# A change to a kernel

A Trainium2 kernel in raw Bass. Each change is traced through the code before it is run; then its result is given, and at the end why.

## The inputs

From the reference program:

~~~python
kernel_name = 'mk_xattn_ffn_d1_seqx_r8_b68cb5'
~~~

The reference program's inputs, by name, type and shape:

~~~text
x: float32 [8, 256, 128]
ctx_1024: float32 [8, 256, 128]
L0_xattn_W_Q: float32 [128, 128]
L0_xattn_W_K: float32 [128, 128]
L0_xattn_W_V: float32 [128, 128]
L0_xattn_W_O: float32 [128, 128]
L0_ffn_Wr: float32 [128, 8]
L0_ffn_br: float32 [8]
L0_ffn_W1: float32 [8, 128, 256]
L0_ffn_b1: float32 [8, 256]
L0_ffn_W2: float32 [8, 256, 128]
L0_ffn_b2: float32 [8, 128]
~~~

## The kernel

This version passes the check below. Parts that the changes do not touch are left out, as marked.

~~~python
from contextlib import ExitStack
import concourse.bass as bass
from concourse import mybir
F32 = mybir.dt.float32
F32R = mybir.dt.float32r
U32 = mybir.dt.uint32
I32 = mybir.dt.int32
ALU = mybir.AluOpType
ACT = mybir.ActivationFunctionType
AX = mybir.AxisListType
P = 128
EPS = 1e-5
def build(nc, x, ctx_t, w_attn, wr, br, w1, b1_t, w2, b2, out):
    B, S, D = x.shape
    H, DH = 8, D // 8
    E, HID = w1.shape[0], w1.shape[2]
    TT = S // P
    NT = B * TT
    HC = HID // P
    PAIRS = H // 2
    UNITS = TT * TT
    HQ = H * P
# ... lines 23 to 33 stand in the diff
        def ps(name, shape, dt=F32):
            return stack.enter_context(nc.psum_tensor(name, shape, dt))
        def sem(name):
            return stack.enter_context(nc.semaphore(name))
        ident = sb("ident", [P, P])
        neg_ident = sb("neg_ident", [P, P], F32R)
        iota8_u = sb("iota8_u", [P, E], U32)
        neg_half = sb("neg_half", [P, NT])
        minus_one = sb("minus_one", [P, NT])
# ... lines 43 to 53 left out
        x_all = sb("x_all", [P, NT, D])
        ctxT = sb("ctxT", [P, B, S])
        ln1_stats = sb("ln1_stats", [P, NT, 6])
        ln1_mv = sb("ln1_mv", [P, NT, 2])
        ln1_var = sb("ln1_var", [P, NT])
        ln1_rstd = sb("ln1_rstd", [P, NT])
        ln1_neg = sb("ln1_neg", [P, NT])
        ln1_off = sb("ln1_off", [P, NT])
        xn = sb("xn", [P, 3, TT, D])
        xnT = sb("xnT", [P, S])
        q_parts = sb("q_parts", [P, 2, S], F32R)
        k_parts = sb("k_parts", [P, 2, S], F32R)
        k_stack = sb("k_stack", [P, 2, PAIRS, S], F32R)
        q_stack = sb("q_stack", [P, 2, PAIRS, 2, S], F32R)
        v_pad = sb("v_pad", [P, 4, TT, H, 32])
        q_scratch = nc.dram_tensor("q_scratch", (2, P, 2, S), F32, kind="Internal").ap()
        k_scratch = nc.dram_tensor("k_scratch", (2, 2, P, 2, S), F32, kind="Internal").ap()
        shift_m = sb("shift_m", [P, 2, P], F32R)
        e_sb = sb("e_sb", [P, UNITS, HQ])
        half_sum = sb("half_sum", [P, HQ // 2])
        quarter_sum = sb("quarter_sum", [P, HQ // 4])
# ... lines 75 to 81 stand in the diff
        ln2_mv = sb("ln2_mv", [P, TT, 2])
        ln2_var = sb("ln2_var", [P, TT])
        ln2_rstd = sb("ln2_rstd", [P, TT])
        ln2_neg = sb("ln2_neg", [P, TT])
        ln2_off = sb("ln2_off", [P, TT])
        x1n = sb("x1n", [P, TT, D])
        x1T_hi = sb("x1T_hi", [P, 2, S], F32R)
        x1T_lo = sb("x1T_lo", [P, 2, S], F32R)
# ... lines 90 to 99 left out
        gatesT = sb("gatesT", [E, S])
        hT = sb("hT", [P, 2, HC, S])
# ... lines 102 to 104 left out
        h_ps = ps("h_ps", [P, HC * S])
        y_ps = ps("y_ps", [P, 2, BANK])
        misc_ps = ps("misc_ps", [P, BANK])
# ... lines 108 to 116 left out
        ln1_step, ln1_var_made, ln1_rstd_made, ln1_off_step, ln1_off_made, xn_made = (
            sem("ln1_step"), sem("ln1_var_made"), sem("ln1_rstd_made"), sem("ln1_off_step"), sem("ln1_off_made"),
            sem("xn_made"))
        xnT_done, xnT_taken = sem("xnT_done"), sem("xnT_taken")
        q_done, q_hi_made, q_lo_made = sem("q_done"), sem("q_hi_made"), sem("q_lo_made")
        k_done, k_hi_made, k_lo_made = sem("k_done"), sem("k_hi_made"), sem("k_lo_made")
        q_spilled, k_spilled, k_spilled2 = sem("q_spilled"), sem("k_spilled"), sem("k_spilled2")
        k_stack_in, q_stack_in = [sem("k_stack_in0"), sem("k_stack_in1")], [sem("q_stack_in0"), sem("q_stack_in1")]
        v_done, v_taken = sem("v_done"), sem("v_taken")
# ... lines 126 to 129 left out
        av_done, heads_taken, wo_done, x1_made = (
            sem("av_done"), sem("heads_taken"), sem("wo_done"), sem("x1_made"))
        ln2_step, ln2_var_made, ln2_neg_made, ln2_rstd_made, ln2_off_made, x1n_made = (
            sem("ln2_step"), sem("ln2_var_made"), sem("ln2_neg_made"), sem("ln2_rstd_made"), sem("ln2_off_made"),
            sem("x1n_made"))
        x1T_done, x1T_hi_made, x1T_lo_made = sem("x1T_done"), sem("x1T_hi_made"), sem("x1T_lo_made")
        logits_done, logits_made, router_step, gap_made, gap_exp_made, gates_made = (
            sem("logits_done"), sem("logits_made"), sem("router_step"), sem("gap_made"), sem("gap_exp_made"),
            sem("gates_made"))
        gatesT_done, gatesT_taken, b2_done, b2_added = (
            sem("gatesT_done"), sem("gatesT_taken"), sem("b2_done"), sem("b2_added"))
        h_done, relu_made, y_done, gated = sem("h_done"), sem("relu_made"), sem("y_done"), sem("gated")
        stored = [sem("stored0"), sem("stored1")]
        ROUTER_STEPS = 7
        def wait(eng, semaphore, n):
            if n > 0:
# ... lines 146 to 160 stand in the diff
            def spill_k(b):
                sp.wait_ge(k_hi_made, b + 1)
                sp.wait_ge(k_lo_made, b + 1)
                for part, spilled in enumerate((k_spilled, k_spilled2)):
                    src = k_parts[:, part, :].bitcast(F32).unsqueeze(1).to_broadcast([P, 2, S])
                    sp.dma_start(k_scratch[b % 2, part], src).then_inc(spilled, 16)
            def spill_q(b):
                sp.wait_ge(q_hi_made, b + 1)
                sp.wait_ge(q_lo_made, b + 1)
                sp.dma_start(q_scratch[b % 2], q_parts[:].bitcast(F32)).then_inc(q_spilled, 16)
            def load_k_stack(b):
                sp.wait_ge(k_spilled, 16 * (b + 1))
                sp.wait_ge(k_spilled2, 16 * (b + 1))
                wait(sp, scores_done, UNITS * (b - 1))
                for copy in range(2):
                    src = k_scratch[b % 2, copy].rearrange("(j r) c s -> (r c) j s", r=2 * DH)
                    sp.dma_start(k_stack[64 * copy:64 * copy + 64, b % 2, :, :].bitcast(F32),
                                 src).then_inc(k_stack_in[b % 2], 16)
            def load_q_stack(b):
                sp.wait_ge(q_spilled, 16 * (b + 1))
                wait(sp, scores_done, UNITS * (b - 1))
                if b < 2:
                    sp.wait_ge(q_zeroed[b], 1)
                src = q_scratch[b % 2].rearrange("(j o d) c s -> o (d c) j s", o=2, d=DH)
                for copy in range(2):
                    for odd in range(2):
                        row = 64 * copy + 32 * odd
                        sp.dma_start(q_stack[row:row + 32, b % 2, :, odd, :].bitcast(F32),
                                     src[odd]).then_inc(q_stack_in[b % 2], 16)
# ... lines 190 to 212 stand in the diff
            spill_k(0)
            spill_q(0)
            load_k_stack(0)
            load_q_stack(0)
            spill_k(1)
            spill_q(1)
# ... lines 219 to 282 stand in the diff
                                          w_qkvo[:, 2, :], start=True, stop=True)
                mm.then_inc(v_done, 1)
            def scores(b, u):
                n, kt, qt = UNITS * b + u, u // TT, u % TT
# ... lines 287 to 289 left out
                wait(pe, exp_made, n - 1)
                for j in range(PAIRS):
                    mm = nc.tensor.matmul(
                        score_ps[:, u % 2, 2 * j * P:(2 * j + 2) * P], k_stack[:, b % 2, j, kt * P:(kt + 1) * P],
                        q_stack[:, b % 2, j, :, qt * P:(qt + 1) * P], start=(j % 2 == 0), stop=True,
                        skip_group_check=True)
                mm.then_inc(scores_done, 1)
            def subtract_max(b, u):
                pe.wait_ge(max_made, UNITS * b + u + 1)
                m4 = shift_m[:, u % 2, :].unsqueeze(1).to_broadcast([P, BANK // P, P])
                for half in range(2):
                    mm = nc.tensor.matmul(score_ps[:, u % 2, half * BANK:(half + 1) * BANK], neg_ident[:], m4,
                                          start=False, stop=True, skip_group_check=True)
                mm.then_inc(shifted, 1)
            def attend_values(b):
                pe.wait_ge(attn_made, UNITS * (b + 1))
                pe.wait_ge(v_taken, min(b + 3, B))
                wait(pe, gatesT_taken, b)
                for odd in range(2):
                    for kt in range(TT):
# ... lines 310 to 316 stand in the diff
                pe.wait_ge(heads_taken, b + 1)
                for t in range(TT):
                    mm = nc.tensor.matmul(misc_ps[:, t * P:(t + 1) * P], headsT[:, t * P:(t + 1) * P],
                                          w_qkvo[:, 3, :], start=True, stop=True)
                mm.then_inc(wo_done, 1)
            def transpose_gates(b):
                pe.wait_ge(gates_made, b + 1)
                pe.wait_ge(v_taken, min(b + 4, B))
# ... lines 325 to 345 stand in the diff
                if roomy(j):
                    pe.wait_ge(exp_made, UNITS * B)
                    pe.wait_ge(relu_made, j - 1 if roomy(j - 1) else j)
                else:
                    wait(pe, relu_made, j)
                for c in range(HC):
                    for k, (w, xt) in enumerate(((w1_lo, x1T_hi), (w1_hi, x1T_lo), (w1_hi, x1T_hi))):
# ... lines 353 to 360 stand in the diff
                wait(pe, gated, j - 1)
                for t in range(TT):
                    for c in range(HC):
# ... lines 364 to 413 stand in the diff
                act.wait_ge(done, b + 1)
                nc.scalar.activation(dst, src, ACT.Copy).then_inc(made, 1)
            def normalise(dst, src, off, rstd, t):
                return nc.scalar.activation(dst, src, ACT.Identity, bias=off[:, t:t + 1], scale=rstd[:, t:t + 1])
            def make_xn(b):
                act.wait_ge(ln1_off_made, 1 if b == 2 else 2)
                wait(act, xnT_done, b - 2)
                for t in range(TT * b, TT * b + TT):
                    op = normalise(xn[:, b % 3, t - TT * b, :], x_all[:, t, :], ln1_off, ln1_rstd, t)
                op.then_inc(xn_made, 1)
            def make_x1n(b):
                act.wait_ge(ln2_off_made, b + 1)
                wait(act, x1T_done, b)
# ... lines 427 to 445 stand in the diff
                wait(act, av_done, b - 3)
                if b == 0:
                    act.wait_ge(v_zeroed, 1)
                dst = v_pad[:, b % 4].rearrange("p k (j o) (a d) -> p (k j) (o a) d", o=2, d=DH)[:, :, 0:4:3, :]
                take(dst, misc_ps[:, S:2 * S].rearrange("p (n o d) -> p n o d", o=2, d=DH), v_done, b, v_taken)
            def exponentiate(b, u):
                n = UNITS * b + u
                act.wait_ge(shifted, n + 1)
                wait(act, attn_made, n - 3)
                nc.scalar.activation(e_sb[:, u, :], score_ps[:, u % 2, :], ACT.Exp, scale=SCALE).then_inc(exp_made, 1)
            def invert_sum(b, u):
                n = UNITS * b + u
                act.wait_ge(sum_made, n + 1)
                nc.scalar.activation(log_sum[:, u, :], e_sum[:, u, :], ACT.Ln).then_inc(log_made, 1)
                act.wait_ge(log_made, n + 1)
                nc.scalar.activation(e_rcp[:, u, :], log_sum[:, u, :], ACT.Exp, scale=-1.0).then_inc(rcp_made, 1)
            def take_heads(b):
                wait(act, wo_done, b)
                take(headsT[:], misc_ps[:, 0:S], av_done, b, heads_taken)
            def take_gatesT(b):
                wait(act, b2_done, b)
                take(gatesT[:], misc_ps[0:E, 0:S], gatesT_done, b, gatesT_taken)
# ... lines 468 to 475 stand in the diff
                    op = nc.scalar.activation(hT[:, j % 2, c, :], hidden(j)[:, c * S:(c + 1) * S], ACT.Relu,
                                              bias=b1_sb[:, e * HC + c:e * HC + c + 1])
                op.then_inc(relu_made, 1)
            def split_w1(e):
# ... lines 480 to 521 stand in the diff
            act.dma_start(x_all[:, TT:2 * TT, :], x_rows[:, TT:2 * TT, :]).then_inc(x1_in, 16)
            act.dma_start(ctxT[:, 1, :], ctx_t[1]).then_inc(ctx_in[1], 16)
            act.dma_start(ctxT[:, 2, :], ctx_t[2]).then_inc(ctx_in[2], 16)
            act.dma_start(x_all[:, 2 * TT:NT, :], x_rows[:, 2 * TT:NT, :]).then_inc(x_in, 16)
            act.dma_start(wr_sb[:], wr).then_inc(small_in, 16)
# ... lines 527 to 544 stand in the diff
                for t in range(lo, hi):
                    op = nc.vector.bn_stats(ln1_stats[:, t, :], x_all[:, t, :])
                op.then_inc(ln1_step, 1)
                dve.wait_ge(ln1_step, 2 * at + 1)
                for t in range(lo, hi):
                    op = nc.vector.bn_aggr(ln1_mv[:, t, :], ln1_stats[:, t, :])
                op.then_inc(ln1_step, 1)
                dve.wait_ge(ln1_step, 2 * at + 2)
                nc.vector.tensor_scalar(ln1_var[:, lo:hi], ln1_mv[:, lo:hi, 1], EPS, None, ALU.add).then_inc(ln1_var_made, 1)
            def ln1_end(b, at):
                dve.wait_ge(ln1_rstd_made, at + 1)
                for t in range(TT * b, TT * b + TT):
                    op = nc.vector.tensor_scalar(xn[:, b % 3, t - TT * b, :], x_all[:, t, :], ln1_mv[:, t, 0:1], ln1_rstd[:, t:t + 1],
                                                 ALU.subtract, ALU.mult)
                op.then_inc(xn_made, 1)
# ... lines 560 to 565 stand in the diff
            def ln2(b):
                dve.wait_ge(x1_made, b + 1)
# ... lines 568 to 570 left out
                dve.wait_ge(ln2_step, 2 * b + 1)
                for t in range(TT):
# ... lines 573 to 579 stand in the diff
                dve.wait_ge(hi_made, b + 1)
                nc.vector.tensor_tensor(dst, misc_ps[:, half * S:(half + 1) * S], hi.bitcast(F32), ALU.subtract).then_inc(made, 1)
            def q_lo(b):
                low_part(q_parts[:, 1, :], 0, q_parts[:, 0, :], q_hi_made, b, q_lo_made)
            def k_lo(b):
                wait(dve, k_spilled2, 16 * b)
                low_part(k_parts[:, 1, :], 1, k_parts[:, 0, :], k_hi_made, b, k_lo_made)
            def x1T_low(b):
                wait(dve, h_done, E * (b - 1))
                low_part(x1T_lo[:, b % 2, :], 1, x1T_hi[:, b % 2, :], x1T_hi_made, b, x1T_lo_made)
            def head_max(b, u):
                dve.wait_ge(scores_done, UNITS * b + u + 1)
                nc.vector.tensor_reduce(shift_m[:, u % 2, :], score_ps[:, u % 2, :].rearrange("p (h q) -> p q h", h=H),
                                        AX.X, ALU.max).then_inc(max_made, 1)
            def normalize(b, u):
# ... lines 595 to 609 stand in the diff
                at = ROUTER_STEPS * b
                dve.wait_ge(logits_made, b + 1)
# ... lines 612 to 614 left out
                dve.wait_ge(router_step, at + 1)
# ... lines 616 to 619 left out
                dve.wait_ge(router_step, at + 2)
# ... lines 621 to 623 left out
            def make_gates(b):
                at = ROUTER_STEPS * b + 3
                dve.wait_ge(gap_exp_made, b + 1)
                nc.vector.tensor_scalar(gap_exp1[:], gap_exp[:], 1.0, None, ALU.add).then_inc(router_step, 1)
                dve.wait_ge(router_step, at + 1)
                nc.vector.reciprocal(gate_of[:, 0, :], gap_exp1[:]).then_inc(router_step, 1)
                dve.wait_ge(router_step, at + 2)
                nc.vector.tensor_tensor(gate_of[:, 1, :], gate_of[:, 0, :], gap_exp[:], ALU.mult).then_inc(router_step, 1)
                dve.wait_ge(router_step, at + 3)
                nc.vector.tensor_tensor(gated_onehot[:], onehot[:], gate_of[:].unsqueeze(3).to_broadcast([P, 2, TT, E]),
# ... lines 634 to 641 stand in the diff
                    dve.wait_ge(gates_made, b + 1)
                if e == B2_AFTER + 1:
                    dve.wait_ge(b2_added, b + 1)
                if e == E - 1:
                    wait(dve, stored[b % 2], 16 * (b // 2))
# ... lines 647 to 653 left out
            def add_b2(b):
                dve.wait_ge(b2_done, b + 1)
# ... lines 656 to 688 stand in the diff
            ln1_end(0, 0)
            k_lo(0)
            q_lo(0)
            dve.wait_ge(ident_made, 1)
            nc.vector.tensor_scalar(neg_ident[:], ident[:], -1.0, None, ALU.mult).then_inc(neg_ident_made, 1)
            dve.wait_ge(x1_in, 16)
            ln1(TT, 2 * TT, 1)
            ln1_end(1, 1)
            k_lo(1)
            nc.vector.memset(v_pad[:], 0.0).then_inc(v_zeroed, 1)
# ... lines 699 to 713 stand in the diff
                pool.wait_ge(ln1_var_made, at + 1)
                nc.gpsimd.tensor_tensor(ln1_rstd[:, lo:hi], ln1_var[:, lo:hi], neg_half[:, lo:hi],
                                        ALU.pow).then_inc(ln1_rstd_made, 1)
            def ln1_rest(lo, hi, at):
                ln1_rstd_of(lo, hi, at)
                nc.gpsimd.tensor_tensor(ln1_neg[:, lo:hi], ln1_mv[:, lo:hi, 0], minus_one[:, lo:hi],
                                        ALU.mult).then_inc(ln1_off_step, 1)
                pool.wait_ge(ln1_off_step, at - 1)
                pool.wait_ge(ln1_rstd_made, at + 1)
                nc.gpsimd.tensor_tensor(ln1_off[:, lo:hi], ln1_neg[:, lo:hi], ln1_rstd[:, lo:hi],
                                        ALU.mult).then_inc(ln1_off_made, 1)
            def head_sum(b, u):
                n = UNITS * b + u
# ... lines 727 to 735 left out
            def ln2_end(b):
                pool.wait_ge(ln2_var_made, b + 1)
                wait(pool, x1n_made, b)
# ... lines 739 to 741 left out
                nc.gpsimd.tensor_tensor(ln2_off[:], ln2_neg[:], ln2_rstd[:], ALU.mult).then_inc(ln2_off_made, 1)
            def split_w1(e):
# ... lines 744 to 757 stand in the diff
            pool.wait_ge(ident_zeroed, 1)
            nc.gpsimd.affine_select(out=ident[:], in_=ident[:], compare_op=ALU.not_equal, fill=1.0, base=0,
                                    pattern=[[-1, P]], channel_multiplier=1).then_inc(ident_made, 1)
            pool.wait_ge(neg_half_made, 2)
            ln1_rstd_of(0, TT, 0)
            ln1_rstd_of(TT, 2 * TT, 1)
# ... lines 764 to 772 stand in the diff
    import concourse.bacc as bacc
    from concourse.bass_utils import run_bass_kernel_spmd
    E, HID = L0_ffn_b1.shape
# ... lines 776 to 798 left out
~~~

## The check

Each version is built for the chip and then run in the instruction-level simulator with its race detector on. The run must end, and the outputs must be finite and agree with the reference within bounds. A version can fail by a data race, a semaphore race, a deadlock, NaN or inf, wrong values, a read of memory that it has not written, or a refusal by the build. The simulator fills memory that was never written with NaN and refuses most reads of bytes that still belong to an earlier tile. The race detector takes semaphore waits and drains, with what follows from them, as order. Queue order serves between TensorE's matmuls and transposes, except in the row-tile case below; on another engine it does not order a compute instruction's write after an earlier compute instruction's read, whatever the distance. It also counts as data races, when nothing orders them, two engines on one PSUM bank and 32-partition quadrant, reads included; two matmuls from different row tiles of one tiling mode into one bank and quadrant; and two Pool instructions in which different Q7 cores both read or both write the same 16 partitions, the cores being counted from each operand's start partition. A wait on an engine's compute instruction covers its earlier compute instructions. Most reads of SBUF or PSUM bytes last written under another tensor's name are refused, padding included.

## Change 1, to the kernel above

~~~diff
--- before.py
+++ after.py
@@ -23,11 +23,8 @@
     BANK = 512
     SCALE = float(DH) ** -0.5
     assert D == P and S == 256 and UNITS == 4 and HC == 2 and E == 8
-    SLOTS = 2 * UNITS
-    UP_AT, DOWN_AT, ACC_AT = SLOTS + 6, SLOTS + 7, SLOTS + 8
+    PERIODS = B + 5
     B2_AFTER = 2
-    TURNS = SLOTS * B + ACC_AT
-    SPLIT_AT = 2
     with ExitStack() as stack:
         def sb(name, shape, dt=F32):
             return stack.enter_context(nc.sbuf_tensor(name, shape, dt))
@@ -75,7 +72,7 @@
         e_sum = sb("e_sum", [P, UNITS, P])
         log_sum = sb("log_sum", [P, UNITS, P])
         e_rcp = sb("e_rcp", [P, UNITS, P])
-        attn = sb("attn", [P, TT, H, S])
+        attn = sb("attn", [P, 2, TT, H, S])
         headsT = sb("headsT", [P, S])
         x1 = sb("x1", [P, TT, D])
         ln2_stats = sb("ln2_stats", [P, TT, 6])
@@ -146,15 +143,10 @@
                 eng.wait_ge(semaphore, n)
         def there(b):
             return 0 <= b < B
-        def expert_at(m, at):
-            return m - at if 0 <= m - at < E * B else None
         def roomy(j):
-            return j + UP_AT >= SLOTS * B
+            return j >= E * (B - 1) - 2
         def hidden(j):
             return score_ps[:, 0, 0:HC * S] if roomy(j) and j % 2 else h_ps[:]
-        def roles(m):
-            i, s = divmod(m, SLOTS)
-            return i, s, i - 1, i - 2, i + 2
         block = stack.enter_context(nc.Block())
         @block.sync
         def _(sp):
@@ -190,23 +182,19 @@
             def store(b):
                 sp.wait_ge(gated, E * (b + 1))
                 sp.dma_start(out[b].rearrange("(t p) d -> p t d", p=P), y_out[:, b % 2]).then_inc(stored[b % 2], 16)
-            def turn(m):
-                i, s, f, g, coming = roles(m)
-                if m == 0:
+            def period(i):
+                if i == 2:
                     sp.dma_start(w1_sb[:], w1.rearrange("e d h -> d e h")).then_inc(w1_in, 16)
-                if m == 6:
+                if there(i - 5):
+                    store(i - 5)
+                if 2 <= i - 1 < B:
+                    spill_q(i - 1)
+                    load_q_stack(i - 1)
+                if i == 2:
                     sp.dma_start(w2_sb[:], w2.rearrange("e (c p) d -> p (e c) d", p=P)).then_inc(w2_in, 16)
-                if coming < B:
-                    if s == 3:
-                        spill_k(coming)
-                    elif s == 4:
-                        load_k_stack(coming)
-                    elif s == 6:
-                        spill_q(coming)
-                    elif s == 7:
-                        load_q_stack(coming)
-                if s == 7 and there(g):
-                    store(g)
+                if i < B:
+                    spill_k(i)
+                    load_k_stack(i)
             x_rows = x.rearrange("b (t p) d -> p (b t) d", p=P)
             sp.dma_start(x_all[:, 0:TT, :], x_rows[:, 0:TT, :]).then_inc(x0_in, 16)
             sp.dma_start(ctxT[:, 0, :], ctx_t[0]).then_inc(ctx_in[0], 16)
@@ -219,64 +207,56 @@
             load_k_stack(1)
             load_q_stack(1)
             sp.dma_start(ctxT[:, 3:B, :], ctx_t[3:B].rearrange("b d s -> d b s")).then_inc(ctx_rest_in, 16)
-            for m in range(TURNS):
-                turn(m)
+            for i in range(2, PERIODS):
+                period(i)
             for k in range(2):
                 sp.wait_ge(stored[k], 16 * len(range(k, B, 2)))
         @block.tensor
         def _(pe):
-            def project_k(b, f):
+            def project_k(b):
                 pe.wait_ge(ctx_in[b] if b < 3 else ctx_rest_in, 16)
                 if b == 1:
-                    pe.wait_ge(q_hi_made, 1)
                     pe.wait_ge(q_lo_made, 1)
-                if b > 1:
-                    pe.wait_ge(v_taken, b)
-                    wait(pe, heads_taken, f + 1)
+                elif b == 2:
+                    pe.wait_ge(v_taken, 2)
+                elif b > 2:
+                    pe.wait_ge(x1_made, b - 2)
                 nc.tensor.matmul(misc_ps[:, S:2 * S], w_qkvo[:, 1, :], ctxT[:, b, :], start=True, stop=True).then_inc(k_done, 1)
-            def transpose_tokens(b, f, g):
-                if there(b):
-                    pe.wait_ge(xn_made, b + 1)
-                    pe.wait_ge(k_hi_made, b + 1)
+            def transpose_xn(b):
+                pe.wait_ge(xn_made, b + 1)
+                if b >= 4:
+                    pe.wait_ge(b2_added, b - 3)
+                else:
                     pe.wait_ge(k_lo_made, b + 1)
-                if there(f):
-                    pe.wait_ge(x1_made, f + 1)
-                    pe.wait_ge(x1n_made, f + 1)
-                if there(g):
-                    pe.wait_ge(b2_added, g + 1)
-                if there(b):
-                    for t in range(TT):
-                        mm = nc.tensor.transpose(misc_ps[:, t * P:(t + 1) * P], xn[:, b % 3, t, :], ident[:])
-                    mm.then_inc(xnT_done, 1)
-                if there(f):
-                    for t in range(TT):
-                        mm = nc.tensor.transpose(misc_ps[:, S + t * P:S + (t + 1) * P], x1n[:, t, :], ident[:])
-                    mm.then_inc(x1T_done, 1)
+                for t in range(TT):
+                    mm = nc.tensor.transpose(misc_ps[:, t * P:(t + 1) * P], xn[:, b % 3, t, :], ident[:])
+                mm.then_inc(xnT_done, 1)
+            def transpose_x1n(b):
+                pe.wait_ge(x1n_made, b + 1)
+                if there(b + 3):
+                    pe.wait_ge(xnT_taken, b + 4)
+                else:
+                    pe.wait_ge(b2_added, b)
+                for t in range(TT):
+                    mm = nc.tensor.transpose(misc_ps[:, S + t * P:S + (t + 1) * P], x1n[:, t, :], ident[:])
+                mm.then_inc(x1T_done, 1)
             def project_q(b):
                 pe.wait_ge(xnT_taken, b + 1)
+                wait(pe, logits_made, b - 2)
                 nc.tensor.matmul(misc_ps[:, 0:S], w_qkvo[:, 0, :], xnT[:], start=True, stop=True).then_inc(q_done, 1)
             def route(b):
                 if b == 0:
                     pe.wait_ge(wr_hi_made, 1)
                     pe.wait_ge(wr_lo_made, 1)
+                pe.wait_ge(x1T_lo_made, b + 1)
                 for t in range(TT):
                     tok = slice(t * P, (t + 1) * P)
                     for k, (xt, w) in enumerate(((x1T_hi, wr_lo), (x1T_lo, wr_hi), (x1T_hi, wr_hi))):
                         mm = nc.tensor.matmul(misc_ps[:, S + t * E:S + (t + 1) * E], xt[:, b % 2, tok], w[:],
                                               start=(k == 0), stop=(k == 2), skip_group_check=True)
                 mm.then_inc(logits_done, 1)
-            def project_q_and_route(b, f):
-                if there(f):
-                    pe.wait_ge(x1T_hi_made, f + 1)
-                    pe.wait_ge(x1T_lo_made, f + 1)
-                if there(b):
-                    project_q(b)
-                if there(f):
-                    route(f)
-            def project_v(b, f):
-                pe.wait_ge(q_hi_made, max(b + 1, 2))
+            def project_v(b):
                 pe.wait_ge(q_lo_made, max(b + 1, 2))
-                wait(pe, logits_made, f + 1)
                 wait(pe, v_taken, b)
                 for t in range(TT):
                     mm = nc.tensor.matmul(misc_ps[:, S + t * P:S + (t + 1) * P], ctxT[:, b, t * P:(t + 1) * P],
@@ -310,7 +290,7 @@
                         for g in range(PAIRS):
                             h = 2 * g + odd
                             mm = nc.tensor.matmul(misc_ps[32 * g:32 * g + 32, 0:S], v_pad[:, b % 4, kt, h, :],
-                                                  attn[:, kt, h, :], start=(odd == 0 and kt == 0),
+                                                  attn[:, b % 2, kt, h, :], start=(odd == 0 and kt == 0),
                                                   stop=(odd == 1 and kt == TT - 1))
                 mm.then_inc(av_done, 1)
             def project_out(b):
@@ -325,21 +305,20 @@
                 for t in range(TT):
                     mm = nc.tensor.transpose(misc_ps[0:E, t * P:(t + 1) * P], gates[:, b % 2, t, :], ident[:])
                 mm.then_inc(gatesT_done, 1)
-            def gated_b2(b, f, coming):
+            def gated_b2(b):
                 pe.wait_ge(gatesT_taken, b + 1)
-                if there(f):
-                    pe.wait_ge(x1_made, f + 1)
-                if there(coming):
-                    pe.wait_ge(k_hi_made, coming + 1)
-                    pe.wait_ge(k_lo_made, coming + 1)
+                if there(b + 4):
+                    pe.wait_ge(k_lo_made, b + 5)
+                elif there(b + 1):
+                    pe.wait_ge(x1_made, b + 2)
                 for t in range(TT):
                     mm = nc.tensor.matmul(misc_ps[:, t * P:(t + 1) * P], gatesT[:, t * P:(t + 1) * P], b2_sb[:],
                                           start=True, stop=True)
                 mm.then_inc(b2_done, 1)
-            def expert_up(j):
-                b, e = divmod(j, E)
-                pe.wait_ge(x1T_hi_made, b + 1)
-                pe.wait_ge(x1T_lo_made, b + 1)
+            def expert_up(b, e):
+                j = E * b + e
+                if e == 0:
+                    pe.wait_ge(x1T_lo_made, b + 1)
                 if b == 0:
                     pe.wait_ge(w1_hi_made, e + 1)
                     pe.wait_ge(w1_lo_made, e + 1)
@@ -353,8 +332,8 @@
                         mm = nc.tensor.matmul(hidden(j)[:, c * S:(c + 1) * S], w[:, e, c * P:(c + 1) * P], xt[:, b % 2, :],
                                               start=(k == 0), stop=(k == 2))
                 mm.then_inc(h_done, 1)
-            def expert_down(j):
-                e = j % E
+            def expert_down(b, e):
+                j = E * b + e
                 if j == 0:
                     pe.wait_ge(w2_in, 16)
                 pe.wait_ge(relu_made, j + 1)
@@ -364,50 +343,82 @@
                         mm = nc.tensor.matmul(y_ps[:, j % 2, t * D:(t + 1) * D], hT[:, j % 2, c, t * P:(t + 1) * P],
                                               w2_sb[:, e * HC + c, :], start=(c == 0), stop=(c == HC - 1))
                 mm.then_inc(y_done, 1)
-            def turn(m):
-                i, s, f, g, coming = roles(m)
-                if s == 1 and there(f):
+            def period(i):
+                kv, coming, now, f, g, old = i, i - 1, i - 2, i - 3, i - 4, i - 5
+                if 2 <= coming < B:
+                    transpose_xn(coming)
+                if there(old):
+                    expert_up(old, 6)
+                if there(f):
+                    subtract_max(f, 3)
+                if there(g):
+                    transpose_x1n(g)
+                if there(old):
+                    expert_down(old, 5)
+                if there(now):
+                    scores(now, 0)
+                if there(old):
+                    expert_up(old, 7)
+                    expert_down(old, 6)
+                if there(g):
+                    route(g)
+                    expert_up(g, 0)
+                if there(old):
+                    expert_down(old, 7)
+                if there(now):
+                    scores(now, 1)
+                if 2 <= coming < B:
+                    project_q(coming)
+                if there(g):
+                    expert_up(g, 1)
+                if there(now):
+                    subtract_max(now, 0)
+                if there(g):
+                    expert_down(g, 0)
+                if 2 <= coming < B:
+                    project_v(coming)
+                if there(g):
+                    expert_up(g, 2)
+                    expert_down(g, 1)
+                    transpose_gates(g)
+                if there(now):
+                    scores(now, 2)
+                    subtract_max(now, 1)
+                if there(g):
+                    expert_up(g, 3)
+                if there(f):
                     attend_values(f)
-                if s % 2 == 0:
-                    n = m // 2
-                    if n < UNITS * B:
-                        subtract_max(n // UNITS, n % UNITS)
-                    if n + 1 < UNITS * B:
-                        scores((n + 1) // UNITS, (n + 1) % UNITS)
-                if s == 0 and there(g):
-                    transpose_gates(g)
-                if s == 2:
-                    if there(coming):
-                        project_k(coming, f)
-                    if there(f):
-                        project_out(f)
-                if (j := expert_at(m, UP_AT)) is not None:
-                    expert_up(j)
-                if s == 3 and there(g):
-                    gated_b2(g, f, coming)
-                elif s == 4:
-                    transpose_tokens(coming, f, g)
-                elif s == 5:
-                    project_q_and_route(coming, f)
-                elif s == 6 and there(coming):
-                    project_v(coming, f)
-                if (j := expert_at(m, DOWN_AT)) is not None:
-                    expert_down(j)
+                if there(now):
+                    subtract_max(now, 2)
+                if there(g):
+                    expert_down(g, 2)
+                if there(f):
+                    project_out(f)
+                if there(g):
+                    expert_up(g, 4)
+                if there(now):
+                    scores(now, 3)
+                if kv < B:
+                    project_k(kv)
+                if there(g):
+                    expert_down(g, 3)
+                    expert_up(g, 5)
+                    gated_b2(g)
+                    expert_down(g, 4)
             pe.wait_ge(ident_made, 1)
             pe.wait_ge(wq_in, 16)
-            project_k(0, -1)
-            transpose_tokens(0, -1, -1)
+            project_k(0)
+            transpose_xn(0)
             project_q(0)
-            project_k(1, -1)
-            transpose_tokens(1, -1, -1)
+            project_k(1)
+            transpose_xn(1)
             project_q(1)
-            scores(0, 0)
-            project_v(0, -1)
-            project_v(1, -1)
+            project_v(0)
+            project_v(1)
             pe.wait_ge(neg_ident_made, 1)
             pe.wait_ge(small_in, 64)
-            for m in range(TURNS):
-                turn(m)
+            for i in range(2, PERIODS):
+                period(i)
         @block.scalar
         def _(act):
             def take(dst, src, done, b, made):
@@ -427,19 +438,16 @@
                 for t in range(TT):
                     op = normalise(x1n[:, t, :], x1[:, t, :], ln2_off, ln2_rstd, t)
                 op.then_inc(x1n_made, 1)
-            def take_k_hi(b, f):
-                wait(act, x1_made, f + 1)
+            def take_k_hi(b):
                 wait(act, k_spilled, 16 * b)
                 take(k_parts[:, 0, :], misc_ps[:, S:2 * S], k_done, b, k_hi_made)
-            def take_xnT(b, f):
-                wait(act, x1T_done, f + 1)
+            def take_xnT(b):
                 wait(act, q_done, b)
                 take(xnT[:], misc_ps[:, 0:S], xnT_done, b, xnT_taken)
             def take_x1T_hi(b):
                 wait(act, h_done, E * (b - 1))
                 take(x1T_hi[:, b % 2, :], misc_ps[:, S:2 * S], x1T_done, b, x1T_hi_made)
-            def take_q_hi(b, f):
-                wait(act, logits_done, f + 1)
+            def take_q_hi(b):
                 wait(act, q_spilled, 16 * b)
                 take(q_parts[:, 0, :], misc_ps[:, 0:S], q_done, b, q_hi_made)
             def take_v(b):
@@ -468,8 +476,8 @@
             def gap_power(b):
                 act.wait_ge(gap_made, b + 1)
                 nc.scalar.activation(gap_exp[:], gap[:], ACT.Exp).then_inc(gap_exp_made, 1)
-            def relu(j):
-                e = j % E
+            def relu(b, e):
+                j = E * b + e
                 act.wait_ge(h_done, j + 1)
                 wait(act, y_done, j - 1)
                 for c in range(HC):
@@ -480,42 +488,60 @@
                 if e == 0:
                     act.wait_ge(w1_in, 16)
                 nc.scalar.activation(w1_hi[:, e, :], w1_sb[:, e, :], ACT.Copy).then_inc(w1_hi_made, 1)
-            def turn(m):
-                i, s, f, g, coming = roles(m)
-                if s % 2 == 0:
-                    n = m // 2
-                    if n < UNITS * B:
-                        exponentiate(n // UNITS, n % UNITS)
-                if s == 0 and there(g):
+            def period(i):
+                kv, coming, now, f, g, old = i, i - 1, i - 2, i - 3, i - 4, i - 5
+                if there(g):
+                    make_x1n(g)
+                if 2 <= coming < B:
+                    take_xnT(coming)
+                if there(old):
+                    relu(old, 6)
+                if there(g):
+                    take_x1T_hi(g)
+                if there(f):
+                    exponentiate(f, 3)
+                if there(old):
+                    relu(old, 7)
+                if there(f):
+                    invert_sum(f, 2)
+                if there(g):
+                    relu(g, 0)
+                if kv < B:
+                    make_xn(kv)
+                if 2 <= coming < B:
+                    take_q_hi(coming)
+                if there(g):
+                    gap_power(g)
+                    relu(g, 1)
+                if there(now):
+                    exponentiate(now, 0)
+                if there(f):
+                    invert_sum(f, 3)
+                if 2 <= coming < B:
+                    take_v(coming)
+                if there(g):
+                    relu(g, 2)
                     take_gatesT(g)
-                if s == 1 and there(f):
+                if there(now):
+                    exponentiate(now, 1)
+                    invert_sum(now, 0)
+                if there(g):
+                    relu(g, 3)
+                if there(f):
                     take_heads(f)
-                if s == 5:
-                    if there(coming):
-                        take_xnT(coming, f)
-                    if there(f):
-                        take_x1T_hi(f)
-                if s % 2 == 0:
-                    n = m // 2 - 1
-                    if 0 <= n < UNITS * B:
-                        invert_sum(n // UNITS, n % UNITS)
-                if s == 3 and there(coming):
-                    take_k_hi(coming, f)
-                if s == 6 and there(coming):
-                    take_q_hi(coming, f)
-                if s == 7 and there(f):
-                    gap_power(f)
-                if (j := expert_at(m, UP_AT)) is not None:
-                    relu(j)
-                if s == 3 and there(f):
-                    make_x1n(f)
-                if s == 7:
-                    if there(coming):
-                        take_v(coming)
-                    if there(i + 3):
-                        make_xn(i + 3)
-                if 0 <= m - SPLIT_AT < E:
-                    split_w1(m - SPLIT_AT)
+                if there(now):
+                    exponentiate(now, 2)
+                if there(g):
+                    relu(g, 4)
+                if kv < B:
+                    take_k_hi(kv)
+                if there(now):
+                    invert_sum(now, 1)
+                if there(g):
+                    relu(g, 5)
+                if now < 2:
+                    for e in range(4 * now, 4 * now + 4):
+                        split_w1(e)
             act.dma_start(w_qkvo[:], w_attn).then_inc(wq_in, 16)
             nc.scalar.preload_act_table_set("natural_log_exp_and_others")
             x_rows = x.rearrange("b (t p) d -> p (b t) d", p=P)
@@ -527,18 +553,17 @@
             act.dma_start(br_sb[:], br.unsqueeze(0).to_broadcast([P, E])).then_inc(small_in, 16)
             act.dma_start(b1_sb[:], b1_t).then_inc(small_in, 16)
             act.dma_start(b2_sb[:], b2).then_inc(small_in, 16)
-            take_k_hi(0, -1)
-            take_xnT(0, -1)
-            take_q_hi(0, -1)
-            take_k_hi(1, -1)
-            take_xnT(1, -1)
-            take_q_hi(1, -1)
-            make_xn(2)
+            take_k_hi(0)
+            take_xnT(0)
+            take_q_hi(0)
+            take_k_hi(1)
+            take_xnT(1)
+            take_q_hi(1)
             take_v(0)
             take_v(1)
             act.wait_ge(small_in, 64)
-            for m in range(TURNS):
-                turn(m)
+            for i in range(2, PERIODS):
+                period(i)
         @block.vector
         def _(dve):
             def ln1(lo, hi, at):
@@ -560,6 +585,7 @@
             def add_residual(b):
                 dve.wait_ge(wo_done, b + 1)
                 wait(dve, gated, E * b - E + 1)
+                wait(dve, x1n_made, b)
                 nc.vector.tensor_tensor(x1[:].rearrange("p t d -> p (t d)"), misc_ps[:, 0:S],
                                         x_all[:, TT * b:TT * b + TT, :].rearrange("p t d -> p (t d)"),
                                         ALU.add).then_inc(x1_made, 1)
@@ -573,7 +599,6 @@
                     op = nc.vector.bn_aggr(ln2_mv[:, t, :], ln2_stats[:, t, :])
                 op.then_inc(ln2_step, 1)
                 dve.wait_ge(ln2_step, 2 * b + 2)
-                wait(dve, x1n_made, b)
                 nc.vector.tensor_scalar(ln2_var[:], ln2_mv[:, :, 1], EPS, None, ALU.add).then_inc(ln2_var_made, 1)
                 nc.vector.tensor_scalar(ln2_neg[:], ln2_mv[:, :, 0], -1.0, None, ALU.mult).then_inc(ln2_neg_made, 1)
             def low_part(dst, half, hi, hi_made, b, made):
@@ -595,15 +620,13 @@
                 kt, qt = u // TT, u % TT
                 dve.wait_ge(rcp_made, UNITS * b + u + 1)
                 if u == 0:
-                    wait(dve, av_done, b)
-                nc.vector.tensor_tensor(attn[:, kt, :, qt * P:(qt + 1) * P],
+                    wait(dve, av_done, b - 1)
+                nc.vector.tensor_tensor(attn[:, b % 2, kt, :, qt * P:(qt + 1) * P],
                                         e_sb[:, u, :].rearrange("p (h q) -> p h q", h=H),
                                         e_rcp[:, u, :].unsqueeze(1).to_broadcast([P, H, P]),
                                         ALU.mult).then_inc(attn_made, 1)
-            def take_logits(b, coming):
+            def take_logits(b):
                 dve.wait_ge(logits_done, b + 1)
-                if there(coming):
-                    dve.wait_ge(q_hi_made, coming + 1)
                 nc.vector.tensor_tensor(logits[:], misc_ps[:, S:S + TT * E].rearrange("p (t e) -> p t e", e=E),
                                         br_sb[:].unsqueeze(1).to_broadcast([P, TT, E]), ALU.add).then_inc(logits_made, 1)
             def choose_experts(b):
@@ -634,8 +657,8 @@
                                         ALU.mult).then_inc(router_step, 1)
                 dve.wait_ge(router_step, at + 4)
                 nc.vector.tensor_tensor(gates[:, b % 2], gated_onehot[:, 0], gated_onehot[:, 1], ALU.add).then_inc(gates_made, 1)
-            def add_expert(j):
-                b, e = divmod(j, E)
+            def add_expert(b, e):
+                j = E * b + e
                 dve.wait_ge(y_done, j + 1)
                 wait(dve, gated, j)
                 if e == 0:
@@ -656,33 +679,58 @@
                 dve.wait_ge(gated, E * b + B2_AFTER + 1)
                 nc.vector.tensor_tensor(acc[:].rearrange("p t d -> p (t d)"), misc_ps[:, 0:S],
                                         acc[:].rearrange("p t d -> p (t d)"), ALU.add).then_inc(b2_added, 1)
-            def turn(m):
-                i, s, f, g, coming = roles(m)
-                n = m // 2
-                if s % 2 == 1 and n + 1 < UNITS * B:
-                    head_max((n + 1) // UNITS, (n + 1) % UNITS)
-                if s == 2 and there(f):
+            def period(i):
+                kv, coming, now, f, g, old = i, i - 1, i - 2, i - 3, i - 4, i - 5
+                if there(old):
+                    add_expert(old, 5)
+                if there(now):
+                    head_max(now, 0)
+                if there(old):
+                    add_expert(old, 6)
+                if there(g):
+                    take_logits(g)
+                    choose_experts(g)
+                if there(f):
+                    normalize(f, 2)
+                if 2 <= coming < B:
+                    q_lo(coming)
+                if there(old):
+                    add_expert(old, 7)
+                if there(g):
+                    make_gates(g)
+                if there(now):
+                    head_max(now, 1)
+                if there(f):
+                    normalize(f, 3)
+                if there(now):
+                    head_max(now, 2)
+                if there(g):
+                    add_expert(g, 0)
+                if there(now):
+                    normalize(now, 0)
+                if there(g):
+                    add_expert(g, 1)
+                if there(f):
                     add_residual(f)
+                if there(g):
+                    add_expert(g, 2)
+                if there(f):
                     ln2(f)
-                if s == 3 and there(coming):
-                    k_lo(coming)
-                if s == 3 and there(g):
+                if kv < B:
+                    k_lo(kv)
+                if there(now):
+                    head_max(now, 3)
+                if there(g):
                     add_b2(g)
-                if s == 5 and there(f):
+                    add_expert(g, 3)
+                if there(now):
+                    normalize(now, 1)
+                if i == 2:
+                    ln1(3 * TT, NT, 3)
+                if there(g):
+                    add_expert(g, 4)
+                if there(f):
                     x1T_low(f)
-                if (j := expert_at(m, ACC_AT)) is not None:
-                    add_expert(j)
-                if s == 6:
-                    if there(f):
-                        take_logits(f, coming)
-                    if there(coming):
-                        q_lo(coming)
-                    if there(f):
-                        choose_experts(f)
-                if s == 7 and there(f):
-                    make_gates(f)
-                if s % 2 == 0 and 0 <= n - 1 < UNITS * B:
-                    normalize((n - 1) // UNITS, (n - 1) % UNITS)
             nc.vector.memset(q_stack[:, 0].bitcast(F32), 0.0).then_inc(q_zeroed[0], 1)
             dve.wait_ge(x0_in, 16)
             ln1(0, TT, 0)
@@ -699,15 +747,13 @@
             q_lo(1)
             dve.wait_ge(x_in, 16)
             ln1(2 * TT, 3 * TT, 2)
-            head_max(0, 0)
-            ln1(3 * TT, NT, 3)
             dve.wait_ge(small_in, 64)
             nc.vector.tensor_copy(wr_hi[:], wr_sb[:]).then_inc(wr_hi_made, 1)
             dve.wait_ge(wr_hi_made, 1)
             nc.vector.tensor_tensor(wr_lo[:], wr_sb[:], wr_hi[:].bitcast(F32), ALU.subtract).then_inc(wr_lo_made, 1)
             dve.wait_ge(pool_made, 1)
-            for m in range(TURNS):
-                turn(m)
+            for i in range(2, PERIODS):
+                period(i)
         @block.gpsimd
         def _(pool):
             def ln1_rstd_of(lo, hi, at):
@@ -744,14 +790,25 @@
                 pool.wait_ge(w1_hi_made, e + 1)
                 nc.gpsimd.tensor_tensor(w1_lo[:, e, :], w1_sb[:, e, :], w1_hi[:, e, :].bitcast(F32),
                                         ALU.subtract).then_inc(w1_lo_made, 1)
-            def turn(m):
-                i, s, f, g, coming = roles(m)
-                if s == 2 and there(f):
+            def period(i):
+                now, f = i - 2, i - 3
+                if there(now):
+                    head_sum(now, 0)
+                    if now < 2:
+                        split_w1(4 * now)
+                    head_sum(now, 1)
+                    if now < 2:
+                        split_w1(4 * now + 1)
+                if there(f):
                     ln2_end(f)
-                if s % 2 == 0 and m // 2 < UNITS * B:
-                    head_sum(m // 2 // UNITS, m // 2 % UNITS)
-                if 0 <= m - SPLIT_AT < E:
-                    split_w1(m - SPLIT_AT)
+                if there(now):
+                    head_sum(now, 2)
+                    head_sum(now, 3)
+                if i == 2:
+                    ln1_rest(3 * TT, NT, 3)
+                if now < 2:
+                    split_w1(4 * now + 2)
+                    split_w1(4 * now + 3)
             nc.gpsimd.memset(neg_half[:], -0.5).then_inc(neg_half_made, 1)
             nc.gpsimd.memset(minus_one[:], -1.0).then_inc(neg_half_made, 1)
             nc.gpsimd.memset(ident[:], 0.0).then_inc(ident_zeroed, 1)
@@ -764,9 +821,8 @@
             nc.gpsimd.memset(q_stack[:, 1].bitcast(F32), 0.0).then_inc(q_zeroed[1], 1)
             nc.gpsimd.iota(iota8_u[:].bitcast(I32), pattern=[[1, E]], base=0, channel_multiplier=0).then_inc(pool_made, 1)
             ln1_rest(2 * TT, 3 * TT, 2)
-            ln1_rest(3 * TT, NT, 3)
-            for m in range(TURNS):
-                turn(m)
+            for i in range(2, PERIODS):
+                period(i)
 def kernel(x, ctx_1024, L0_xattn_W_Q, L0_xattn_W_K, L0_xattn_W_V, L0_xattn_W_O, L0_ffn_Wr, L0_ffn_br,
            L0_ffn_W1, L0_ffn_b1, L0_ffn_W2, L0_ffn_b2):
     import numpy as np
~~~

### Trace

1. The hunks in order.
- Constants: `PERIODS = B + 5` replaces the slot constants.
- `attn` gains a leading dimension of 2, growing from 16 KiB to 32 KiB per partition.
- `roomy` gets a new bound on the expert index `j`.
- SP: `period` replaces `turn`; spills, loads and stores are reordered, and the `w1_sb` load moves to i == 2.
- PE: new waits around `misc_ps` and a new issue order.
- ACT: `make_xn(2)` leaves the prologue, and a new order puts `split_w1` last.
- DVE: the `x1n_made` wait moves to `add_residual`, `attn[:, b % 2]` is used, and `ln1(3 * TT, NT, 3)` moves into i == 2.
- Pool: `head_sum` is interleaved with `split_w1`, and `ln1_rest(3 * TT, NT, 3)` moves into i == 2.

2. Space. The total cannot be formed, because tensor lines are left out. The printed large buffers (`e_sb` 16, `q_stack` 16, `attn` 32, three w1 copies 24, and others of 8 KiB or less) leave no sign of nearing the 208 KiB that the Trainium skill's SBUF page calls usable. PSUM declarations do not change.

3. `misc_ps` is one bank, so each PE write must follow every ACT or DVE read of it.
- At i = 5, `transpose_xn(4)` waits `b2_added` 1, the last reader from period 4.
- `transpose_x1n(1)` waits `xnT_taken` 5, which is xnT of batch 4.
- `route(1)` waits `x1T_lo_made` 2.
- `project_q(4)` waits `logits_made` 2, batch 1.
- `project_v(4)` waits `q_lo_made` 5.
- `transpose_gates(1)` waits `v_taken` min(5, B).
- `attend_values(2)` waits `gatesT_taken` 2.
- `project_k(5)`, if it exists, waits `x1_made` 3, batch 2.
- `gated_b2(1)` waits `k_lo_made` 6, or `x1_made` 3 when batch 5 does not exist.

Each link names the reader just before it. At i = 2 the only misc write is `project_k(2)`, behind `v_taken` 2. Ordered throughout.

4. Does `roomy` let a hidden product land on live scores? The first odd roomy j is E*(B-1)-1, batch B-2, expert 7, in period B+3. `pe.wait_ge(exp_made, UNITS * B)` precedes it, and the last exponentiation is `exponentiate(f, 3)` in period B+2. That line orders the reuse.

5. `attn` reuse: `normalize` at u == 0 waits `av_done` b - 1, so batch b - 2, the previous holder of that half, has been read. The reader uses `attn[:, b % 2, kt, h, :]`. The index and the wait agree.

6. Moved `x1n_made` wait: `add_residual(b)` waits `x1n_made` b before it overwrites `x1`, and `ln2(b)` follows it on DVE. `x1n_made` b is itself behind `ln2_off_made` b, so Pool has finished with the former ln2 values. The moved wait covers both.

7. Now the queues for i = 2, where now = 0, kv = 2, coming = 1 and f, g and old are absent. Pool issues `head_sum(0, 0)`, `split_w1(0)`, `head_sum(0, 1)`, `split_w1(1)`, `head_sum(0, 2)`, `head_sum(0, 3)`, `ln1_rest`, `split_w1(2)`, `split_w1(3)`. ACT issues `make_xn(2)`, `exponentiate(0, 0)`, `exponentiate(0, 1)`, `invert_sum(0, 0)`, `exponentiate(0, 2)`, `take_k_hi(2)`, `invert_sum(0, 1)`, then `split_w1(0)` to `split_w1(3)`.

8. Question: can Pool pass `split_w1(0)`? Its wait is `pool.wait_ge(w1_hi_made, e + 1)`, so `w1_hi_made` >= 1. The only increment of that semaphore in view is ACT's `nc.scalar.activation(w1_hi[:, e, :], w1_sb[:, e, :], ACT.Copy).then_inc(w1_hi_made, 1)`. Its first issue is after `invert_sum(0, 1)`, at the tail `if now < 2: for e in range(4 * now, 4 * now + 4)`. The ACT prologue calls no `split_w1`.

9. Can ACT pass `invert_sum(0, 1)`? There n = 1, and `act.wait_ge(sum_made, n + 1)` needs `sum_made` >= 2. The body of `head_sum` is left out, but `sum_made` is not incremented in any printed ACT, DVE, PE or SP line, and `invert_sum` asks for one count per unit. So count 2 comes from `head_sum(0, 1)`, and `head_sum(0, 0)` supplies count 1. `head_sum(0, 1)` stands behind `split_w1(0)` on Pool, and a wait halts that engine's stream.

10. The ring closes: Pool at `split_w1(0)` needs `w1_hi_made` 1, which ACT gives only past `invert_sum(0, 1)`. ACT there needs `sum_made` 2, which Pool gives only past `split_w1(0)`. Engines follow their own instruction streams, as the Trainium skill's architecture page states, and the Trainium skill's PSUM page calls the ScalarE and GpSimdE queues strict FIFO. No timing breaks this.

Before the change, ACT's `split_w1(0)` came in turn 2, whose `invert_sum` was unit 0, and Pool's `head_sum` of unit 1 came ahead of `split_w1(0)` in that same turn. The new order loses that slack.

11. Is the stall reached cleanly? ACT reaches it if scores 0 to 2 of batch 0 are produced. `scores(0, 2)` needs `exp_made` 1, and the three subtractions need `max_made` 1 to 3. DVE issues `head_max(0, 0)`, `head_max(0, 1)` and `head_max(0, 2)` before `normalize(0, 0)`, so these pass. `take_k_hi(2)` needs `k_done` 3, and `project_k(2)` needs `scores(0, 3)` issued first, with `exp_made` 2, which is available. DVE then blocks at `normalize(0, 1)` on `rcp_made` 2, PE blocks in period 3 on xn or later work, and SP follows.

12. Other long-range waits: `x1T_low(f)` at DVE's period end needs next-period ACT and PE work, and those start with `make_x1n(g)` and `transpose_x1n(g)`, which need only earlier DVE work. Pool's `head_sum(now, 3)` likewise waits for the next period's `exponentiate(f, 3)`, which would be free to run. Neither adds a cycle.

13. Weighing: the `misc_ps`, `attn` and `score_ps` reuses are ordered, and no race was found in the prologue or in period 2. The circular wait between Pool and ACT in the first period holds on every schedule, so the forecast is that the run stops for ever in period 2.

Verdict before the run: it deadlocks (chance of passing: 3 in 100).

### Result

The version deadlocked.

~~~text
DeadlockException: Deadlock detected!
simulate(): machine quiescent with 51 timeline(s) still parked — deadlock:
  core 0 I-101: parked on SemWait { wait: SyncWait { sync_type: semaphore, id: 132, ant_name: Some("q_hi_made"), wait_mode: sem_ge_imm, wait_value: Some(3), wait_reg: None }, receive_overhead_ns: 0 }
  core 0 I-1842: parked on SemWait { wait: SyncWait { sync_type: semaphore, id: 151, ant_name: Some("sum_made"), wait_mode: sem_ge_imm, wait_value: Some(2), wait_reg: None }, receive_overhead_ns: 8 }
  core 0 I-2580: parked on SemWait { wait: SyncWait { sync_type: semaphore, id: 153, ant_name: Some("rcp_made"), wait_mode: sem_ge_imm, wait_value: Some(2), wait_reg: None }, receive_overhead_ns: 7 }
[cut]
~~~

## Trying a fix

Steps 8 to 10 found it: `sum_made` at 2 is ACT's `invert_sum(0, 1)`, and `rcp_made` at 2 is DVE's `normalize(0, 1)` behind it. SP's `q_hi_made` at 3 is downstream. Pool's `split_w1(4 * now)` repeats the ring at now = 1, so both early splits move.

~~~diff
--- before.py
+++ after.py
@@ -795,9 +795,5 @@
                 if there(now):
                     head_sum(now, 0)
-                    if now < 2:
-                        split_w1(4 * now)
                     head_sum(now, 1)
-                    if now < 2:
-                        split_w1(4 * now + 1)
                 if there(f):
                     ln2_end(f)
@@ -808,4 +804,6 @@
                     ln1_rest(3 * TT, NT, 3)
                 if now < 2:
+                    split_w1(4 * now)
+                    split_w1(4 * now + 1)
                     split_w1(4 * now + 2)
                     split_w1(4 * now + 3)
~~~

Pool now issues `head_sum(now, 1)` before any split, so ACT can pass `invert_sum(now, 1)` and give `w1_hi_made`. The four splits wait for `head_sum(now, 3)`, fed by ACT's next period before `relu(g, 0)`; only `expert_up` in later work needs `w1_lo_made`. No buffer or count changes. Tracing periods 2 to 5 found no second ring, though left-out waits and the last periods remain a moderate risk. Chance of passing: 87 in 100.

The patched version passed the check.

The pass bears out the ring and shows that no second fault was hidden behind it; the patched version was not run on a chip. The patch cures the ring. It gives up Pool's interleaving of the first two splits with the head sums: all four head sums, `head_sum(now, 3)` included, now come ahead of them. By the printed lines only `split_w1(4 * now)` closed the ring. `split_w1(4 * now + 1)` already stood behind `head_sum(now, 1)`, so its move was not needed; no run tested the smaller patch. By the printed lines, moving ACT's copies ahead of `invert_sum(now, 1)` would also open the ring, but no run tested that.

## Why change 1 failed

The code's waits decide this, together with the Trainium skill's PSUM page, which calls the ScalarE and GpSimdE queues strict FIFO: an instruction queued behind an unmet wait cannot meet it. In the first kernel, turn 2 put ACT's `split_w1(0)` after `invert_sum` of unit 0, and Pool's after `head_sum` of unit 1. A chip would hang as well, since the skill's page on hangs names unsatisfiable semaphore waits as a cause.

The trace in hindsight. Steps 8 to 10 decided it, with the cause the message supports. The printed part of the message shows ACT's wait on `sum_made`; Pool's wait on `w1_hi_made` is not in it and follows from the code.

Step 9 rested partly on the left-out body of `head_sum`; the parked wait on `sum_made` 2 bears it out. Step 11's DVE stall is confirmed by `rcp_made` 2. Step 2 counts the three w1 copies among the printed buffers, but their declarations are in left-out lines; the forecast did not rest on it.

Step 12 is false in "which need only earlier DVE work": `make_x1n` waits on `ln2_off_made`, which Pool raises in `ln2_end`, and `transpose_x1n(g)` waits on `x1n_made` and, where batch `b + 3` exists, `xnT_taken`, both ACT work for those batches. The step's finding of no further cycle stands: the patched version keeps those waits and passes. That pass also settles, for the check, the reuse of `misc_ps`, `attn` and `score_ps` in steps 3 to 5.

To carry over. When work on in-order engines is re-interleaved, list each engine's order for every period in which that work is issued, and check that no consumer waits ahead of the work its producer engine itself needs before it can produce.
